# A change to a kernel

A Trainium2 kernel in raw Bass. Each change is traced through the code before it is run; then its result is given, and at the end why.

## The inputs

The reference program's inputs, by name, type and shape:

~~~text
x: float32 [8, 512, 256]
cond_1024: float32 [8, 256]
mask_BxS_bk1: bool [8, 512]
L0_cond_Wq: float32 [256, 256]
L0_cond_bq: float32 [256]
L0_cond_Wk: float32 [256, 256]
L0_cond_bk: float32 [256]
L0_cond_Wv: float32 [256, 256]
L0_cond_bv: float32 [256]
L0_cond_Wo: float32 [256, 256]
L0_cond_bo: float32 [256]
L0_cond_Wln1: float32 [256, 512]
L0_cond_bln1: float32 [512]
L0_cond_Wln2: float32 [256, 512]
L0_cond_bln2: float32 [512]
L0_cond_W1: float32 [256, 1024]
L0_cond_b1: float32 [1024]
L0_cond_W2: float32 [1024, 256]
L0_cond_b2: float32 [256]
L1_cond_W_mod: float32 [256, 1536]
L1_cond_b_mod: float32 [1536]
L1_cond_W_qkv: float32 [256, 3072]
L1_cond_W_out: float32 [1024, 256]
L1_cond_b_out: float32 [256]
L1_cond_W1: float32 [256, 1024]
L1_cond_b1: float32 [1024]
L1_cond_W2: float32 [1024, 256]
L1_cond_b2: float32 [256]
L2_cond_qkv_w: float32 [768, 256]
L2_cond_qkv_b: float32 [768]
L2_cond_proj_w: float32 [256, 256]
L2_cond_proj_b: float32 [256]
L2_cond_fc1_w: float32 [1024, 256]
L2_cond_fc1_b: float32 [1024]
L2_cond_fc2_w: float32 [256, 1024]
L2_cond_fc2_b: float32 [256]
L2_cond_ada_w: float32 [1536, 256]
L2_cond_ada_b: float32 [1536]
L3_cond_norm1_w: float32 [256]
L3_cond_norm1_b: float32 [256]
L3_cond_norm2_w: float32 [256]
L3_cond_norm2_b: float32 [256]
L3_cond_adaln1_W: float32 [256, 768]
L3_cond_adaln1_b: float32 [768]
L3_cond_adaln2_W: float32 [256, 768]
L3_cond_adaln2_b: float32 [768]
L3_cond_in_proj_W: float32 [256, 1024]
L3_cond_conv_w: float32 [512, 1, 4]
L3_cond_conv_b: float32 [512]
L3_cond_x_proj_W: float32 [512, 80]
L3_cond_dt_proj_W: float32 [16, 512]
L3_cond_dt_proj_b: float32 [512]
L3_cond_A_log: float32 [512, 32]
L3_cond_Dp: float32 [512]
L3_cond_out_proj_W: float32 [512, 256]
L3_cond_w1: float32 [256, 384]
L3_cond_w2: float32 [256, 384]
L3_cond_w3: float32 [384, 256]
~~~

## The kernel

This version passes the check below. Parts that the changes do not touch are left out, as marked.

~~~python
import concourse.bass as bass
from concourse import mybir
import math
from contextlib import ExitStack
from dataclasses import dataclass
FP32 = mybir.dt.float32
FP32R = mybir.dt.float32r
BF16 = mybir.dt.bfloat16
U8 = mybir.dt.uint8
ALU = mybir.AluOpType
ACT = mybir.ActivationFunctionType
AX = mybir.AxisListType
P = 128
B, T, D = 8, 512, 256
TT = T // P
DC = D // P
H = 16
GH = 4
NG = H // GH
MLP = 4 * D
MC = MLP // P
SPLIT = 3
Q_PART = (0, 0, 1, 1, 0, 2)
K_PART = (0, 1, 0, 1, 2, 0)
HD = 16
# ... lines 26 to 36 left out
HID = (int(2 / 3 * 2 * D) + 63) // 64 * 64
# ... lines 38 to 49 left out
    def at(self, name, n):
        return self.of[name], self.batch * self.each.get(name, 0) + n
BASE, END = 51744, 229344
# ... lines 53 to 68 left out
class First:
# ... lines 70 to 101 left out
    def transpose(self, nc, pe, ident, c, to):
        if c == 0:
            pe.wait_ge(*self.S.at("xn", TT))
        for t in range(TT):
            last = nc.tensor.transpose(to[:, t * P:(t + 1) * P], self.xn[:, t, c * P:(c + 1) * P], ident[:, :])
        last.then_inc(self.S["hT_filled"], 1)
    def modulate(self, nc, act, c, of):
        if c == 0:
            act.wait_ge(*self.S.at("cur_ahead", 1))
        act.wait_ge(*self.S.at("hT_filled", c + 1))
        nc.scalar.activation(self.hT[:, c, :], of, ACT.Identity, bias=self.cur[:, self.shift + c:self.shift + c + 1],
                             scale=self.cur[:, self.scale + c:self.scale + c + 1]).then_inc(self.S["hT"], 1)
# ... lines 114 to 120 left out
class Norm:
    def __init__(self, sb, S, ident, half, eps):
        self.S, self.ident, self.half, self.eps = S, ident, half, eps
        self.st = sb("ln_stats", [P, 2, TT, 6], FP32)
        self.mv = sb("ln_mean_var", [P, 2, TT, 2], FP32)
        self.ve = sb("ln_var_eps", [P, 2, TT], FP32)
        self.rs = sb("ln_rstd", [P, 2, TT], FP32)
        self.xn = sb("ln_xn", [P, TT, D], FP32)
# ... lines 129 to 132 left out
        S = self.S
# ... lines 134 to 139 left out
        S = self.S
# ... lines 141 to 147 left out
        S = self.S
# ... lines 149 to 154 left out
        S = self.S
# ... lines 156 to 161 left out
    def scalar(self, nc, act, n, banks, hT, cur, scale, shift):
        S = self.S
        for c in range(DC):
            act.wait_ge(*S.at("hT_filled", DC * n + c + 1))
            nc.scalar.activation(hT[:, c, :], banks[c], ACT.Identity, bias=cur[:, shift + c:shift + c + 1],
                                 scale=cur[:, scale + c:scale + c + 1]).then_inc(S["hT"], 1)
class NormAhead:
    def __init__(self, norm, consts, sb, hT, mod0, n_mod, scale, shift):
        self.norm, self.x, self.mod, self.hT = norm, consts["x"], consts["mod"], hT
        self.mod0, self.n_mod, self.scale, self.shift = mod0, n_mod, scale, shift
        self.cur = sb("cur_ahead", [P, n_mod], FP32)
# ... lines 173 to 179 left out
    def take_columns(self, nc, dve, b):
        nc.vector.tensor_copy(self.cur[:, :], self.mod[:, bass.ds(b, 1), self.mod0:self.mod0 + self.n_mod]
                              .rearrange("p b m -> p (b m)")).then_inc(self.norm.S["cur_ahead"], 1)
# ... lines 183 to 185 left out
    def scalar(self, nc, act, n, banks):
        act.wait_ge(self.norm.S["cur_ahead"], 1)
# ... lines 188 to 203 left out
class Gates:
    def __init__(self, nc, tag, sb, S, mod, columns):
        self.S, self.mod, self.columns = S, mod, columns
        self.rows = sb("gate_rows", [P, len(columns), D], FP32)
        self.dram = nc.dram_tensor(f"{tag}_gates_dram", (B, len(columns), D), FP32, kind="Internal").ap()
    def columns_out(self, sp):
        for k, column in enumerate(self.columns):
            for c in range(DC):
                sp.dma_start(self.dram[:, k, c * P:(c + 1) * P].rearrange("b p -> p b"),
                             self.mod[:, :, column + c],
                             allow_slow_non_contiguous=True).then_inc(self.S["gate_out"], 16)
    def rows_in(self, sp, b):
        if b == 0:
            sp.wait_ge(self.S["gate_out"], 16 * DC * len(self.columns))
        sp.dma_start(self.rows[:, :, :].rearrange("p k n -> p (k n)"),
                     self.dram[b].rearrange("k n -> (k n)").unsqueeze(0)
                     .broadcast_to([P, len(self.columns) * D])).then_inc(self.S["gate_rows"], 16)
def residual(nc, dve, S, banks, bias, gate, tmp, x_b, n, filled):
    steps = (bias is not None) + (gate is not None) + 1
    for k in range(2):
        done = 2 * steps * n + steps * k
# ... lines 225 to 228 left out
        for n_row, (row, op) in enumerate(rows):
            nc.vector.tensor_tensor(tmp[:, k, :, :], tmp[:, k, :, :] if n_row else y, over(row), op)\
                .then_inc(S["res"], 1)
            dve.wait_ge(*S.at("res", done + n_row + 1))
# ... lines 233 to 236 left out
def mlp_tensor(nc, pe, S, banks, hT, w1, w2, g, norm, ahead=None):
# ... lines 238 to 258 left out
def mlp_scalar(nc, act, S, banks, b1, g, func, ahead):
    for j in range(MC):
        act.wait_ge(*S.at("up_filled", j + 1))
        nc.scalar.activation(g[:, j, :], banks[2 + j % 4], func, bias=b1[:, j:j + 1]).then_inc(S["gelu"], 1)
        if j + 1 == AHEAD_AT:
            ahead()
class Modulation:
    FIRST, REST = range(0, MOD1), range(MOD1, MODS)
    def __init__(self, nc, consts, io, sb, banks):
        self.nc, self.io, self.c = nc, io, consts
        self.mod, self.ident, self.ones = consts["mod"], consts["ident"], consts["ones"]
# ... lines 270 to 282 left out
        self.done = 0
# ... lines 284 to 308 left out
    def constants(self, pool):
        nc, s_c = self.nc, self.s_consts
        nc.gpsimd.memset(self.ident[:, :], 0.0).then_inc(s_c, 1)
        pool.wait_ge(s_c, 1)
        nc.gpsimd.affine_select(out=self.ident[:, :], in_=self.ident[:, :], compare_op=ALU.not_equal, fill=1.0,
                                base=0, pattern=[[-1, P]], channel_multiplier=1).then_inc(s_c, 1)
        nc.gpsimd.memset(self.ones[:, :], 1.0).then_inc(s_c, 1)
# ... lines 316 to 320 left out
    def fill(self, pe, m):
# ... lines 322 to 336 left out
    def columns(self, dve, n, scales):
# ... lines 338 to 343 left out
        dve.wait_ge(self.s_steps, self.done)
        for col in scales:
            self.step(nc.vector.tensor_scalar(mod[:, :, col:col + DC], mod[:, :, col:col + DC], 1.0, None, ALU.add))
        dve.wait_ge(self.s_steps, self.done)
    def first_columns(self, dve):
        self.columns(dve, 0, [MOD0, MOD0 + 2 * DC])
    def rest_columns(self, dve):
# ... lines 351 to 358 left out
        dve.wait_ge(self.s_steps, self.done)
# ... lines 360 to 369 left out
def narrow_attention_layer(nc, consts, io, tag, mod0, eps, masked, pool_of, regions):
    ident, ones, mod = consts["ident"], consts["ones"], consts["mod"]
# ... lines 372 to 380 left out
    TILES = H * TT
    GT = GH * TT
    LEAD = 24
    LATER = TILES - LEAD
    SLOTS = 3 * GH
    CH = H // DC
    GATES_AT = TILES + 6
    SUMS_AT = LEAD + (NG - 1) * GT + 8
    SPREADS_AT = (SUMS_AT + 4, SUMS_AT + 6, SUMS_AT + 8)
    AHEAD_AT_UP = 7
    QK_BANKS, V_BANKS, UP_BANKS, EARLY_MAX_BANK = (7, 6, 0, 1), (2, 3), (4, 5, 2, 3), 4
    RES_STEPS = 3 if gated else 2
    STATS_AT, SCALED_AT, FILLED_AT = LEAD + 10, LEAD + 14, TILES + 2
# ... lines 394 to 398 left out
    if True:
        sb = Arena(nc, tag, regions)
        wq, wk, wv = (sb(f"w{n}", [P, DC, D], FP32) for n in "qkv")
        wo = sb("wo", [P, NG, D], FP32)
        w1 = sb("w1", [P, DC, MLP], FP32)
        w2 = sb("w2", [P, MC, D], FP32)
        bqk = sb("bqk", [P, 2 * DC], FP32)
        bv, bo, b2 = (sb(n, [P, D], FP32) for n in ("bv", "bo", "b2"))
        b1 = sb("b1", [P, MC], FP32)
        cur = sb("cur", [P, n_mod], FP32)
        qk = sb("qk", [P, 2 * DC, T], FP32)
        parts = sb("parts", [P, 2 * DC, SPLIT, T], BF16)
        qs = sb("q_stack", [k_all, H, T], BF16)
        ks = sb("k_stack", [k_all, H, T], BF16)
        va = sb("v_and_ones", [P, TT, H, 2 * HD], FP32)
        mx = sb("row_max", [P, NG, TT, GH], FP32)
        mrow = sb("max_rows", [GH, 2, T], BF16)
        probs = sb("probs", [P, SLOTS, T], FP32)
# ... lines 417 to 423 stand in the diff
        scratch = nc.dram_tensor(f"{tag}_parts_dram", (DC, 2, P, SPLIT, T), BF16, kind="Internal").ap()
        psum = consts["psum"]
        bank = [psum[:, n, :] for n in range(8)]
        RING0 = 4
        LATE_RING = (6, 0, 1)
        rows_slot = lambda gg: min(GT * (gg + 1) + 2, TILES - 1) - LEAD + gg
        late_slot = lambda n: n - LEAD + sum(n > GT * (gg + 1) + 2 for gg in range(1, NG))
# ... lines 431 to 439 stand in the diff
            "down_filled", "mlp_out", "mlp_res"], {
            "cur_ahead": 1, "stats": 2 * TT, "aggr": 2 * TT, "var_eps": 2, "rstd": 2, "xn": 2 * TT, "hT_filled": 2 * DC,
            "hT": 2 * DC, "cur": 1, "gate_rows": 16, "qk_filled": 2 * DC,
            "v_filled": 2, "qk": 2 * DC, "part1": 2 * DC, "rest": 2 * DC, "part2": 2 * DC, "part3": 2 * DC, "v": 2,
# ... lines 444 to 450 stand in the diff
        hT, hT_mlp = sb("hT", [P, DC, T], FP32), sb("hT_mlp", [P, DC, T], FP32)
        ahead = NormAhead(norm, consts, sb, hT, mod0, n_mod, scale1, shift1)
        gates = Gates(nc, tag, sb, S, mod, [mod0 + gate1, mod0 + gate2]) if gated else None
        LOADS, LATE = 6, 5 + GH
        def load(sp):
            for to, of in ((wq, "wq"), (wk, "wk"), (wv, "wv")):
                sp.dma_start(to[:, :, :], io[tag + of].rearrange("(c p) n -> p c n", p=P)).then_inc(S["load"], 16)
            sp.dma_start(bqk[:, 0:DC], io[tag + "bq"]).then_inc(S["load"], 16)
            sp.dma_start(bqk[:, DC:2 * DC], io[tag + "bk"]).then_inc(S["load"], 16)
            sp.dma_start(bv[:, :], io[tag + "bv"].unsqueeze(0).broadcast_to([P, D])).then_inc(S["load"], 16)
        def late_sync(sp):
            for to, of in ((w1, "w1"), (w2, "w2")):
                sp.dma_start(to[:, :, :], io[tag + of].rearrange("(c p) n -> p c n", p=P)).then_inc(S["late"], 16)
            for to, of in ((bo, "bo"), (b2, "b2")):
                sp.dma_start(to[:, :], io[tag + of].unsqueeze(0).broadcast_to([P, D])).then_inc(S["late"], 16)
            sp.dma_start(b1[:, :], io[tag + "b1"]).then_inc(S["late"], 16)
            if gated:
                gates.columns_out(sp)
            sp.wait_ge(*S.at("zeroed", 1))
            wo_v = io[tag + "wo"].rearrange("(g j d) n -> j d g n", j=GH, d=HD)
            for j in range(GH):
# ... lines 472 to 481 stand in the diff
        def parts_out(sp, m):
            sp.wait_ge(*S.at("part3", m + 1))
            sp.dma_start(scratch[m // 2, m % 2, :, :, :], parts[:, m, :, :]).then_inc(S[f"parts_out{m}"], 16)
        def stack_in(sp, c, which):
            stack, part = ((qs, Q_PART), (ks, K_PART))[which]
            sp.wait_ge(*S.at(f"parts_out{2 * c + which}", 16))
            for s, p_ in enumerate(part):
                of = scratch[c, which, :, p_, :].rearrange("(h d) t -> d h t", d=HD)
                sp.dma_start(stack[s * HD:(s + 1) * HD, c * CH:(c + 1) * CH, :], of).then_inc(S[f"stacks{c}"], 16)
        def max_rows_in(sp, gg, done):
            sp.wait_ge(*S.at("max_part2", done))
            for k in range(2):
                sp.dma_start(qs[k_max + k:k_max + k + 1, gg * GH:(gg + 1) * GH, :],
                             mrow[:, k, :]).then_inc(S["max_rows"], 16)
            sp.wait_ge(*S.at("max_rows", 32 * done))
# ... lines 497 to 513 left out
        def take_qk(dve, m, banks=QK_BANKS):
            if masked and m == 0:
                dve.wait_ge(*S.at("valid_in", 16))
            dve.wait_ge(*S.at("qk_filled", m + 1))
            c = m // 2
            b_col = bqk[:, (m % 2) * DC + c:(m % 2) * DC + c + 1]
            if masked and m % 2 == 0:
                nc.vector.scalar_tensor_tensor(qk[:, m, :], bank[banks[m]], b_col, pm[:, :],
                                               ALU.add, ALU.mult).then_inc(S["qk"], 1)
            else:
                nc.vector.tensor_scalar(qk[:, m, :], bank[banks[m]], b_col, None, ALU.add).then_inc(S["qk"], 1)
        def rest(dve, m):
            dve.wait_ge(*S.at("part1", m + 1))
            nc.vector.tensor_tensor(qk[:, m, :], qk[:, m, :], parts[:, m, 0, :], ALU.subtract).then_inc(S["rest"], 1)
        def part3(dve, m):
            dve.wait_ge(*S.at("part2", m + 1))
            nc.vector.tensor_tensor(parts[:, m, 2, :], qk[:, m, :], parts[:, m, 1, :],
                                    ALU.subtract).then_inc(S["part3"], 1)
        def take_v(dve, k, banks=V_BANKS):
            dve.wait_ge(*S.at("v_filled", k + 1))
# ... lines 534 to 538 left out
        def part1(act, m):
            act.wait_ge(*S.at("qk", m + 1))
            nc.scalar.activation(parts[:, m, 0, :], qk[:, m, :], ACT.Copy).then_inc(S["part1"], 1)
        def part2(act, m):
            act.wait_ge(*S.at("rest", m + 1))
            nc.scalar.activation(parts[:, m, 1, :], qk[:, m, :], ACT.Copy).then_inc(S["part2"], 1)
        def project_qk(pe, m, banks=QK_BANKS):
# ... lines 546 to 549 left out
            last.then_inc(S["qk_filled"], 1)
        def project_v(pe, k, banks=V_BANKS):
# ... lines 552 to 556 left out
            last.then_inc(S["v_filled"], 1)
        def take_max(dve, n, done):
            dve.wait_ge(*S.at("max_filled", done))
            h, t = n // TT, n % TT
            nc.vector.tensor_reduce(mx[:, h // GH, t, h % GH:h % GH + 1], max_bank(n), AX.X,
                                    ALU.max).then_inc(S["max_taken"], 1)
        def make_max_rows(dve, of, done):
            dve.wait_ge(*S.at("maxT_filled", done))
            if done > 1 or S.batch:
                dve.wait_ge(*S.at("max_rows", 32 * (done - 1)))
            nc.vector.tensor_scalar(mrow[:, 0, :], of[0:GH, :], -1.0, None, ALU.mult).then_inc(S["max_part1"], 1)
            dve.wait_ge(*S.at("max_part1", done))
# ... lines 569 to 574 left out
        def early_scores(pe, n, done):
            if n >= RING0:
                pe.wait_ge(*S.at("max_taken", done + n - RING0 + 1))
# ... lines 578 to 586 left out
        def first_sync(sp):
            valid_sync(sp, 0)
            for row in range(k_max, k_all):
                sp.dma_start(ks[row:row + 1, :, :],
                             io["ones16"].unsqueeze(1).broadcast_to([1, H, T])).then_inc(S["ones_in"], 16)
            qkv_sync(sp, 0)
            sp.wait_ge(*S.at("ones_in", 16 * (k_all - k_max)))
            max_rows_in(sp, 0, 1)
        def first_gpsimd(pool):
            nc.gpsimd.memset(va[:, :, :, HD:2 * HD], 1.0).then_inc(S["ones"], 1)
        def second_gpsimd(pool):
            norm.gpsimd(nc, pool, 1)
        def first_tensor_project(pe):
            pe.wait_ge(*S.at("load", 16 * LOADS))
# ... lines 601 to 603 left out
        def first_tensor_norm(pe):
            project_qk(pe, 2, FIRST_QK_BANKS)
            project_qk(pe, 3, FIRST_QK_BANKS)
            for k in range(2):
                pe.wait_ge(*S.at("qk", k + 1))
                project_v(pe, k, FIRST_V_BANKS)
        def second_tensor(pe):
            pe.wait_ge(*S.at("qk", 2 * DC))
# ... lines 612 to 617 left out
        def first_tensor_end(pe):
            pe.wait_ge(*S.at("max_taken", GT))
            max_transposes(pe, 0, bank[EARLY_MAX_BANK])
        def first_vector_stats(dve):
            dve.wait_ge(*S.at("load", 16 * LOADS))
# ... lines 623 to 655 left out
        def second_scalar(act):
            act.wait_ge(*S.at("cur_ahead", 2))
# ... lines 658 to 669 left out
        def alone(setup):
            with nc.Block() as block:
# ... lines 672 to 708 left out
                def _(pe):
# ... lines 710 to 715 left out
                    rest = iter(setup.REST)
# ... lines 717 to 729 left out
        def mlp_residual(pool, x_b):
            over = lambda row: row.unsqueeze(1).broadcast_to([P, 2, D])
            for k in range(2):
                done = RES_STEPS * k - 2 * RES_STEPS
                half, x_half = tmp[:, k, :, :], x_b[:, 2 * k:2 * k + 2, :]
                pool.wait_ge(*S.at("mlp_out", k - 1))
                nc.gpsimd.tensor_tensor(half, half, over(b2[:, :]), ALU.add).then_inc(S["mlp_res"], 1)
                pool.wait_ge(*S.at("mlp_res", done + 1))
                if gated:
                    nc.gpsimd.tensor_tensor(half, half, over(gates.rows[:, 1, :]), ALU.mult).then_inc(S["mlp_res"], 1)
                    pool.wait_ge(*S.at("mlp_res", done + 2))
                nc.gpsimd.tensor_tensor(x_half, x_half, half, ALU.add).then_inc(S["mlp_res"], 1)
        def sync_batch(sp, b, F):
# ... lines 743 to 745 left out
            if F:
                F.load(sp)
            if more:
                valid_sync(sp, b + 1)
            for gg in range(1, NG):
# ... lines 751 to 755 left out
            if more:
                qkv_sync(sp, b + 1)
                max_rows_in(sp, 0, NG)
            if F:
                sp.wait_ge(*S.at("oT", NG))
                F.sync(sp)
        def gpsimd_batch(pool, b, F):
# ... lines 763 to 767 left out
            if F:
                F.gpsimd_begin(pool)
                F.rstd(pool)
                pool.wait_ge(*S.at("oT", NG))
                F.gpsimd_heads(pool)
            norm.gpsimd(nc, pool, 0)
            if more2:
                norm.gpsimd(nc, pool, 1)
            if F:
                F.gpsimd(pool)
                F.gpsimd_second(pool)
        def vector_batch(dve, b, F):
            more, more2, x_b = about(b)
            def normalise(gg):
                dve.wait_ge(*S.at("oT", gg + 1))
# ... lines 783 to 790 stand in the diff
                    .then_inc(S["rec_rep"], 1)
            for n in range(LEAD, TILES + GT):
                if n < TILES:
                    take_max(dve, n, n - LEAD + 1)
                if n == CUR_AT:
                    nc.vector.tensor_copy(cur[:, :], mod[:, b, mod0:mod0 + n_mod]).then_inc(S["cur"], 1)
                if n % GT == 3 and n > LEAD:
                    make_max_rows(dve, slot_bank(rows_slot(n // GT - 1)), n // GT - 1)
                if F and n == STATS_AT:
# ... lines 800 to 815 stand in the diff
            if gated:
                dve.wait_ge(*S.at("gate_rows", 16))
            if S.batch:
                dve.wait_ge(*S.at("mlp_res", 0))
            residual(nc, dve, S, [psum[:, 2:4, 0:D], psum[:, 4:6, 0:D]], bo[:, :],
                     gates.rows[:, 0, :] if gated else None, tmp, x_b, 0, "y_filled")
            norm.stats(nc, dve, x_b, 0)
            if more:
                take_qk(dve, 1)
                rest(dve, 0)
            if F:
                F.vector_stats(dve)
# ... lines 828 to 832 left out
            if more:
                rest(dve, 1)
# ... lines 835 to 838 left out
                rest(dve, 2)
                rest(dve, 3)
# ... lines 841 to 846 left out
            if more:
                for n in range(LEAD):
                    take_max(dve, n, LATER + n + 1)
                    if n == FIRST_ROWS_AT:
                        make_max_rows(dve, bank[EARLY_MAX_BANK], NG)
            if b + 1 >= JOINED:
                residual(nc, dve, S, bank[6:8], b2[:, :], gates.rows[:, 1, :] if gated else None, tmp, x_b, 1,
# ... lines 854 to 856 left out
        def scalar_batch(act, b, F):
            more, more2, x_b = about(b)
            def head_out(gg):
                act.wait_ge(*S.at("av", TT * (gg + 1)))
                nc.scalar.activation(oT[:, gg, :], bank[7], ACT.Copy).then_inc(S["oT"], 1)
            for n in range(0, TILES, 2):
                act.wait_ge(*S.at("st_filled", n // 2 + 1))
                if n >= SLOTS:
                    act.wait_ge(*S.at("av", (n - SLOTS) // GH + 1))
                nc.scalar.activation(probs[:, n % SLOTS:n % SLOTS + 2, :], pair(n), ACT.Exp,
                                     scale=float(HD) ** -0.5).then_inc(S["exp"], 1)
# ... lines 868 to 878 left out
            act.wait_ge(*S.at("cur", 1))
# ... lines 880 to 886 left out
            for j in range(MC):
# ... lines 888 to 893 left out
                nc.scalar.activation(g[:, j, :], bank[UP_BANKS[j % 4]],
                                     ACT.Gelu_apprx_tanh if masked else ACT.Gelu,
                                     bias=b1[:, j:j + 1]).then_inc(S["gelu"], 1)
# ... lines 897 to 907 left out
        def tensor_batch(pe, b, F):
            more, more2, x_b = about(b)
            def slot_free(pe, slot):
                of = slot - len(LATE_RING)
                rows = sum(rows_slot(gg) < of for gg in range(1, NG))
                if rows + 1 < NG and rows_slot(rows + 1) == of:
                    pe.wait_ge(*S.at("max_part2", rows + 1))
                elif of >= 0 or S.batch:
                    pe.wait_ge(*S.at("max_taken", of - rows + 1))
# ... lines 917 to 921 left out
            def max_rows(gg):
                pe.wait_ge(*S.at("max_taken", GT * (gg + 1) - LEAD))
                slot_free(pe, rows_slot(gg))
                max_transposes(pe, gg, slot_bank(rows_slot(gg)))
            def scores_T(n):
                if n % GT == 0 and (n or S.batch):
                    pe.wait_ge(*S.at("max_rows", 32 * (n // GT)))
                if n >= 4:
                    pe.wait_ge(*S.at("exp", n // 2 - 1))
                for i in range(2):
                    gg, k, j = n // GT, n // GH % TT, n % GH + i
                    last = nc.tensor.matmul(pair(n)[:, i, :], ks[0:k_all, gg * GH + j, k * P:(k + 1) * P],
                                            qs[0:k_all, gg * GH + j, :], start=True, stop=True)
                last.then_inc(S["st_filled"], 1)
            def values(q):
                gg, k = q // TT, q % TT
                if k == 0 and gg:
                    pe.wait_ge(*S.at("oT", gg))
                if q == 0 and S.batch:
                    pe.wait_ge(*S.at("mlp_out", 0))
                pe.wait_ge(*S.at("exp", 2 * (q + 1)))
                for j in range(GH):
                    last = nc.tensor.matmul(bank[7][2 * HD * j:2 * HD * (j + 1), :],
# ... lines 945 to 964 stand in the diff
                last.then_inc(S["head_filled"], 1)
            def project_out(t, groups):
                for gg in groups:
                    last = nc.tensor.matmul(psum[:, 2 + t, 0:D], oT[:, gg, t * P:(t + 1) * P], wo[:, gg, :],
                                            start=(gg == 0), stop=(gg == NG - 1))
                return last
            for n in range(LEAD, TILES + GT + LEAD):
                if n < TILES:
                    late_scores(n)
                if n % GT == 2 and LEAD < n < TILES + GT:
                    max_rows(n // GT - 1)
                m = n - LEAD - 1
                if m >= 0 and m % 2 == 0 and m < TILES:
                    scores_T(m)
                if F and n == FILLED_AT:
                    pe.wait_ge(*S.at("max_taken", LATER))
# ... lines 981 to 992 stand in the diff
                        values(q)
            pe.wait_ge(*S.at("exp", TILES // 2))
            pe.wait_ge(*S.at("oT_norm", NG - 1))
            if b == 0:
# ... lines 997 to 1003 stand in the diff
            if more:
                project_qk(pe, 0)
            pe.wait_ge(*S.at("oT_norm", NG))
            for t in range(TT):
                last = project_out(t, (NG - 1,))
                if t % 2:
                    last.then_inc(S["y_filled"], 1)
            if more:
                for m in range(1, 2 * DC):
                    project_qk(pe, m)
                pe.wait_ge(*S.at("res", 1))
                project_v(pe, 0)
# ... lines 1016 to 1023 left out
            for j in range(MC):
# ... lines 1025 to 1029 left out
                for c in range(DC):
                    last = nc.tensor.matmul(bank[UP_BANKS[j % 4]], w1[:, c, j * P:(j + 1) * P],
                                            hT_mlp[:, c, :], start=(c == 0), stop=(c == DC - 1))
                last.then_inc(S["up_filled"], 1)
                if j + 1 == MC and more2:
                    pe.wait_ge(*S.at("qk", 2 * DC))
# ... lines 1036 to 1041 left out
            if more:
                pe.wait_ge(*S.at("qk", 2 * DC))
            early = 0
            for t in range(TT):
                for j in range(MC):
                    last = nc.tensor.matmul(bank[6 + t // 2][:, (t % 2) * D:(t % 2 + 1) * D],
                                            g[:, j, t * P:(t + 1) * P], w2[:, j, :],
# ... lines 1049 to 1051 left out
                    if t and more:
# ... lines 1053 to 1057 left out
                        if early == FIRST_ROWS_AT:
                            pe.wait_ge(*S.at("max_taken", LATER + GT))
# ... lines 1060 to 1096 left out
def wide_attention_layer(nc, consts, io, tag, mod0, eps, pool_of, regions):
    ident, ones, mod, x = consts["ident"], consts["ones"], consts["mod"], consts["x"]
    shift1, scale1, gate1, shift2, scale2, gate2 = (k * DC for k in range(6))
    n_mod = 6 * DC
    PAIRS = H // 2
    UNITS = PAIRS * TT
    LEAD = 2
    EARLY = UNITS - LEAD
    RING = 4
    SLOTS = 4
# ... lines 1107 to 1113 left out
    RES_STEPS = 3
    if True:
        sb = Arena(nc, tag, regions)
        wq, wk, wv = (sb(f"w{n}", [P, DC, INNER1], FP32) for n in "qkv")
        wo = sb("wo", [P, PAIRS, D], FP32)
        w1 = sb("w1", [P, DC, MLP], FP32)
        w2 = sb("w2", [P, MC, D], FP32)
        bo, b2 = (sb(n, [P, D], FP32) for n in ("bo", "b2"))
        b1 = sb("b1", [P, MC], FP32)
        cur = sb("cur", [P, n_mod], FP32)
        qT, kT = sb("qT", [P, RING, T], FP32), sb("kT", [P, RING, T], FP32)
        v = sb("v", [P, RING // 2, TT, 2 * P], FP32)
        neg_max, sums, rec = (sb(n, [P, SLOTS, 2], FP32) for n in ("neg_max", "sums", "rec"))
        probs = sb("probs", [P, SLOTS, 2, T], FP32)
        probs_T = sb("probs_T", [P, 2, 2, TT, T], FP32)
        oT = sb("oT", [P, PAIRS, T], FP32)
        g = sb("g", [P, MC, T], FP32)
        tmp = sb("res_tmp", [P, 2, 2, D], FP32)
        psum = consts["psum"]
        bank = [psum[:, n, :] for n in range(8)]
        S = Semaphores(pool_of, LN_SEMS + [
            "load", "late", "cur", "gate_out", "gate_rows", "proj_filled", "proj", "st_filled", "neg_max", "exp", "rec",
            "normed", "tr_filled0", "tr_filled1", "probs_T0", "probs_T1", "av", "oT", "y_filled", "res", "up_filled",
            "gelu", "down_filled"], {
            "cur_ahead": 1, "stats": 2 * TT, "aggr": 2 * TT, "var_eps": 2, "rstd": 2, "xn": 2 * TT, "hT_filled": 2 * DC,
            "hT": 2 * DC, "cur": 1, "gate_rows": 16, "proj_filled": PROJ, "proj": PROJ,
# ... lines 1140 to 1143 left out
        hT, hT_mlp = sb("hT", [P, DC, T], FP32), sb("hT_mlp", [P, DC, T], FP32)
# ... lines 1145 to 1149 left out
        def load(sp):
            for to, of in ((wq, "wq"), (wk, "wk"), (wv, "wv")):
                sp.dma_start(to[:, :, :], io[tag + of].rearrange("(c p) n -> p c n", p=P)).then_inc(S["load"], 16)
        def late_sync(sp):
            for to, of in ((wo, "wo"), (w1, "w1"), (w2, "w2")):
                sp.dma_start(to[:, :, :], io[tag + of].rearrange("(c p) n -> p c n", p=P)).then_inc(S["late"], 16)
            for to, of in ((bo, "bo"), (b2, "b2")):
                sp.dma_start(to[:, :], io[tag + of].unsqueeze(0).broadcast_to([P, D])).then_inc(S["late"], 16)
            sp.dma_start(b1[:, :], io[tag + "b1"]).then_inc(S["late"], 16)
# ... lines 1159 to 1192 left out
        def exponential(u):
            for j in range(2):
                nc.scalar.activation(probs[:, u % SLOTS, j, :], bank[QK + 2 * (u % 2) + j], ACT.Exp,
                                     bias=neg_max[:, u % SLOTS, j:j + 1],
                                     accum_out=sums[:, u % SLOTS, j:j + 1]).then_inc(S["exp"], 1)
        def reciprocal(u):
            nc.vector.reciprocal(rec[:, u % SLOTS, :], sums[:, u % SLOTS, :]).then_inc(S["rec"], 1)
# ... lines 1200 to 1204 left out
        def first_tensor_project(pe):
            pe.wait_ge(*S.at("load", 16 * 3))
# ... lines 1207 to 1215 left out
        def first_vector_down(dve):
# ... lines 1217 to 1219 left out
            for u in range(LEAD):
                dve.wait_ge(*S.at("exp", 2 * (u + 1)))
# ... lines 1222 to 1230 left out
        def first_gpsimd(pool):
            for u in range(LEAD):
                pool.wait_ge(*S.at("rec", u + 1))
# ... lines 1234 to 1245 left out
        def sync_batch(sp, b, F):
# ... lines 1247 to 1253 left out
            if F:
                sp.wait_ge(*S.at("proj", IN_LOOP))
                F.load(sp)
                sp.wait_ge(*S.at("oT", PAIRS))
                F.sync(sp)
        def gpsimd_batch(pool, b, F):
            more, n_mlp, x_b = about(b)
            for i in range(EARLY):
# ... lines 1262 to 1265 left out
                pool.wait_ge(*S.at("rec", i + 1))
                normalise(i + LEAD)
            norm.gpsimd(nc, pool, n_mlp)
            if more:
                for i in range(EARLY, UNITS):
                    pool.wait_ge(*S.at("rec", i + 1))
                    normalise(i - EARLY)
            if F:
                pool.wait_ge(*S.at("oT", PAIRS))
# ... lines 1275 to 1277 left out
        def vector_batch(dve, b, F):
            more, n_mlp, x_b = about(b)
            nc.vector.tensor_copy(cur[:, :], mod[:, bass.ds(b, 1), mod0:mod0 + n_mod]
                                  .rearrange("p b m -> p (b m)")).then_inc(S["cur"], 1)
# ... lines 1282 to 1284 left out
            def sums_inverted(i):
                dve.wait_ge(*S.at("exp", 2 * (i + 1)))
# ... lines 1287 to 1306 left out
            dve.wait_ge(*S.at("gate_rows", 16))
# ... lines 1308 to 1323 left out
        def scalar_batch(act, b, F):
            more, n_mlp, x_b = about(b)
            def heads_out(pair):
                act.wait_ge(*S.at("av", pair + 1))
                nc.scalar.activation(oT[:, pair, :], bank[PV], ACT.Copy).then_inc(S["oT"], 1)
# ... lines 1329 to 1334 left out
            for u in range(UNITS):
# ... lines 1336 to 1348 left out
                if u in AHEAD_AT_UNIT and more:
                    c = AHEAD_AT_UNIT.index(u)
                    act.wait_ge(*S.at("cur_ahead", 1))
                    act.wait_ge(*S.at("hT_filled", c + 1))
                    nc.scalar.activation(hT[:, c, :], bank[PROJ_BANK], ACT.Identity,
                                         bias=ahead.cur[:, shift1 + c:shift1 + c + 1],
                                         scale=ahead.cur[:, scale1 + c:scale1 + c + 1]).then_inc(S["hT"], 1)
# ... lines 1356 to 1362 left out
            act.wait_ge(*S.at("cur", 1))
# ... lines 1364 to 1368 left out
            for j in range(MC):
# ... lines 1370 to 1372 left out
                nc.scalar.activation(g[:, j, :], bank[UP_BANKS[j % 4]], ACT.Gelu,
                                     bias=b1[:, j:j + 1]).then_inc(S["gelu"], 1)
# ... lines 1375 to 1381 left out
        def tensor_batch(pe, b, F):
# ... lines 1383 to 1393 left out
            def values(pair, k):
                if k == 0:
# ... lines 1396 to 1399 left out
                    if pair:
                        pe.wait_ge(*S.at("oT", pair))
# ... lines 1402 to 1404 left out
                if k == TT - 1:
                    last.then_inc(S["av"], 1)
# ... lines 1407 to 1411 left out
            for u in range(UNITS):
                pair, t = u // TT, u % TT
                if u < EARLY:
                    if u >= LEAD or S.batch:
                        pe.wait_ge(*S.at("exp", 2 * (u - LEAD + 1)))
# ... lines 1417 to 1448 left out
            pe.wait_ge(*S.at("oT", PAIRS - 2))
            if b == 0:
                pe.wait_ge(*S.at("late", 16 * 6))
# ... lines 1452 to 1459 left out
            pe.wait_ge(*S.at("oT", PAIRS))
# ... lines 1461 to 1545 left out
def mamba_layer(nc, consts, io, tag, mod0, eps, store, pool_of, regions):
    ident, ones, mod, x = consts["ident"], consts["ones"], consts["mod"], consts["x"]
# ... lines 1548 to 1555 left out
    RES_STEPS = 2
# ... lines 1557 to 1573 left out
    if True:
        sb = Arena(nc, tag, regions)
# ... lines 1576 to 1579 left out
        w1, w2 = sb("w1", [P, DC, HID], FP32), sb("w2", [P, DC, HID], FP32)
# ... lines 1581 to 1585 left out
        cur = sb("cur", [P, n_mod], FP32)
# ... lines 1587 to 1593 left out
        S = Semaphores(pool_of, LN_SEMS + [
            "zeroed", "load", "load_a", "a_neg", "gather", "late", "cur", "gate_out", "gate_rows", "pads", "in_filled", "in_taken", "tap0", "taps", "xs",
            "dc_filled", "dc", "bT_filled", "bT", "c_out", "dt_filled", "dt", "y_first", "y_init", "dtx",
            "dtxT_filled", "dtxT", "zero", "c_rep", "dtxB", "dtxB_pool", "decay", "bx_filled", "scan",
            "hc", "hc_last", "norm_bias", "mlp_add", "y_sum", "combine", "gated", "y_filled", "res", "up_filled", "silu", "prod",
            "down_filled"], {
# ... lines 1600 to 1611 left out
        bank = [psum[:, n, :] for n in range(8)]
# ... lines 1613 to 1621 left out
        hT = sb("hT", [P, DC, T], FP32)
# ... lines 1623 to 1625 left out
        hT_mlp = sb("hT_mlp", [P, DC, T], FP32)
        tmp = sb("res_tmp", [P, 2, 2, D], FP32)
# ... lines 1628 to 1641 left out
        def load(sp):
# ... lines 1643 to 1736 left out
        def between_vector(dve, x_end, nxt, combine_last):
# ... lines 1738 to 1748 left out
            if end:
                dve.wait_ge(*S.at("gate_rows", 16))
# ... lines 1751 to 1783 left out
        def between_scalar(act, end, begin, nxt):
            if begin and end:
                ahead.scalar(nc, act, 0, bank[0:DC])
                act.wait_ge(*S.at("cur", 1))
# ... lines 1788 to 1790 left out
            elif end:
                act.wait_ge(*S.at("cur", 1))
# ... lines 1793 to 1981 left out
        def first_tensor_project(pe):
            pe.wait_ge(*S.at("load", 16 * LOADS))
# ... lines 1984 to 2062 left out
        def vector_batch(dve, b):
# ... lines 2064 to 2086 left out
            for i in range(UNITS):
# ... lines 2088 to 2096 left out
                if i == RESIDUAL_AFTER[1]:
                    nc.vector.tensor_copy(cur[:, :], mod[:, b, mod0:mod0 + n_mod]).then_inc(S["cur"], 1)
# ... lines 2099 to 2148 left out
        def tensor_batch(pe, b):
            begin, x_of_b = about(b)
            def fill(i):
# ... lines 2152 to 2190 left out
            if b == 0:
                pe.wait_ge(*S.at("late", 16 * 4))
# ... lines 2193 to 2249 left out
    "l3_dtw": lambda a: a["L3_cond_dt_proj_W"], "l3_dtb": lambda a: _columns(a["L3_cond_dt_proj_b"]),
    "l3_alog": lambda a: _by_group(a["L3_cond_A_log"]), "l3_dp": lambda a: _columns(a["L3_cond_Dp"]),
    "l3_wout": lambda a: a["L3_cond_out_proj_W"], "l3_w1": lambda a: a["L3_cond_w1"],
    "l3_w2": lambda a: a["L3_cond_w2"], "l3_w3": lambda a: a["L3_cond_w3"],
}
def _columns(v):
    return v.reshape(-1, P).T
def _by_group(a_log):
    a = a_log.reshape(IC, 2, HB, NS // NJ, NJ)
    return a.transpose(4, 2, 3, 0, 1).reshape(P, NS // NJ * IC * 2)
def _join(axis, *arrays):
    import numpy as np
# ... lines 2262 to 2269 stand in the diff
    (81472, 81536, "neg_max sums"),
    (81536, 97920, "wq wk"),
    (97920, 102016, "ln_xn"),
    (102016, 211424, "qT kT v probs probs_T oT g gate_rows rec"),
    (211424, 215520, "hT"),
    (215520, 219648, "hT_mlp"),
    (219648, 229344, "wv ln_stats ln_mean_var ln_var_eps ln_rstd cur_ahead cur bo"),
]
REGIONS2 = [
    (51744, 81440, "w1 w2 wo rec_rep bo"),
    (81536, 93824, "wq wk wv hT bqk bv cur_ahead"),
    (93824, 97920, "ln_xn"),
    (97920, 102016, "res_tmp"),
    (102016, 118400, "parts hT_mlp"),
    (118400, 126592, "oT"),
# ... lines 2285 to 2291 stand in the diff
    (51744, 81440, "silu_z y w1 w2 w3 wout"),
    (81440, 81536, "conv_w conv_b"),
    (81536, 93824, "win xproj dtw"),
    (93824, 126592, "dt_rep"),
    (126592, 147104, "c_rep h"),
    (126592, 142976, "xs"),
    (147136, 159424, "decay"),
    (147136, 159424, "x_padded"),
    (159424, 180128, "dtx_T b_T gate_rows a_neg gather dtb dp cur mid_stats mid_mean_var mid_var_eps mid_rstd mid_bias"),
    (180128, 196512, "hc"),
    (180128, 196512, "dt"),
    (196544, 229312, "dtx_B"),
    (196544, 212928, "hT_mlp res_tmp hid"),
    (212928, 219648, "dt_and_c gate_diag"),
    (219648, 227840, "ln_xn hT"),
    (228224, 228608, "ln_stats ln_mean_var ln_var_eps ln_rstd cur_ahead"),
]
def program(nc, io, out):
    for name, dt, rows in (("valid", FP32, B), ("valid16", BF16, B), ("bar16", BF16, B), ("ones16", BF16, 1)):
        io[name] = nc.dram_tensor(f"{name}_dram", (rows, T), dt, kind="Internal").ap()
    with ExitStack() as ctx:
        sb = lambda n, s, d: ctx.enter_context(nc.sbuf_tensor(n, s, d))
        consts = {"x": sb("x_sb", [P, B, TT, D], FP32), "ident": sb("ident", [P, P], FP32),
                  "ones": sb("ones", [P, P], FP32), "mod": sb("mod", [P, B, MODS], FP32),
# ... lines 2316 to 2318 left out
        consts["psum"] = ctx.enter_context(nc.psum_tensor("psum", [P, 8, T], FP32))
        first0, alone0, body0 = narrow_attention_layer(nc, consts, io, "l0_", MOD0, 1e-5, False, pools[0], REGIONS0)
# ... lines 2321 to 2352 left out
~~~

## The check

Each version is built for the chip and then run in the instruction-level simulator with its race detector on. The run must end, and the outputs must be finite and agree with the reference within bounds. A version can fail by a data race, a semaphore race, a deadlock, NaN or inf, wrong values, a read of memory that it has not written, or a refusal by the build. The simulator fills memory that was never written with NaN and refuses most reads of bytes that still belong to an earlier tile. The race detector takes semaphore waits and drains, with what follows from them, as order. Queue order serves between TensorE's matmuls and transposes, except in the row-tile case below; on another engine it does not order a compute instruction's write after an earlier compute instruction's read, whatever the distance. It also counts as data races, when nothing orders them, two engines on one PSUM bank and 32-partition quadrant, reads included; two matmuls from different row tiles of one tiling mode into one bank and quadrant; and two Pool instructions in which different Q7 cores both read or both write the same 16 partitions, the cores being counted from each operand's start partition. A wait on an engine's compute instruction covers its earlier compute instructions. Most reads of SBUF or PSUM bytes last written under another tensor's name are refused, padding included.

## Change 1, to the kernel above

~~~diff
--- before.py
+++ after.py
@@ -417,7 +417,6 @@
         oT = sb("oT", [P, NG, T], FP32)
         rec = sb("rec", [P, NG, TT, GH], FP32)
         rec_rep = sb("rec_rep", [P, NG, TT, GH, 2 * HD], FP32)
-        sel_sum = sb("sel_sum", [P, GH], FP32)
         g = sb("g", [P, MC, T], FP32)
         tmp = sb("res_tmp", [P, 2, 2, D], FP32)
         pm = sb("q_valid", [P, T], FP32) if masked else None
@@ -431,9 +430,10 @@
         slot_bank = lambda slot: bank[LATE_RING[slot % len(LATE_RING)]]
         max_bank = lambda n: bank[n % RING0] if n < LEAD else slot_bank(late_slot(n))
         pair = lambda n: psum[:, 4 - 2 * (n // 2 % 2):6 - 2 * (n // 2 % 2), :]
-        sum_cols = lambda gg: bank[6][:, gg * TT * GH:(gg + 1) * TT * GH]
+        SUM_BANKS = (6, 0, 1, 6)
+        sum_cols = lambda gg: bank[SUM_BANKS[gg]].rearrange("p (t j r) -> p t j r", t=TT, r=2 * HD)[:, :, :, HD]
         S = Semaphores(pool_of, LN_SEMS + [
-            "load", "ones", "ones_in", "zeroed", "sel", "late", "cur", "gate_out", "gate_rows", "qk_filled", "v_filled", "qk", "part1", "rest", "part2",
+            "load", "ones", "ones_in", "zeroed", "late", "cur", "gate_out", "gate_rows", "qk_filled", "v_filled", "qk", "part1", "rest", "part2",
             "part3", "v", "parts_out0", "parts_out1", "parts_out2", "parts_out3", "stacks0", "stacks1", "valid_in",
             "mask_in", "max_filled", "max_taken", "maxT_filled", "max_part1", "max_part2", "max_rows", "st_filled",
             "exp", "av", "oT", "sum_filled", "rec", "rec_rep", "head_filled", "oT_norm", "y_filled", "res", "up_filled", "gelu",
@@ -444,7 +444,7 @@
             "parts_out0": 16, "parts_out1": 16, "parts_out2": 16, "parts_out3": 16, "stacks0": 16 * 2 * len(Q_PART),
             "stacks1": 16 * 2 * len(Q_PART), "valid_in": 16, "mask_in": 32, "max_filled": TILES, "max_taken": TILES,
             "maxT_filled": NG, "max_part1": NG, "max_part2": NG, "max_rows": 32 * NG, "st_filled": TILES // 2,
-            "exp": TILES // 2, "av": TT * NG, "oT": NG, "sum_filled": 2, "rec": 2, "rec_rep": 2, "head_filled": NG,
+            "exp": TILES // 2, "av": TT * NG, "oT": NG, "sum_filled": NG, "rec": NG, "rec_rep": 2, "head_filled": NG,
             "oT_norm": NG, "y_filled": 2, "res": 2 * RES_STEPS, "up_filled": MC, "gelu": MC, "down_filled": 2,
             "mlp_out": 2, "mlp_res": 2 * RES_STEPS})
         norm = Norm(sb, S, ident, consts["half"], eps)
@@ -472,10 +472,6 @@
                 sp.dma_start(wo[j * 2 * HD:j * 2 * HD + HD, :, :], wo_v[j]).then_inc(S["late"], 16)
         def late_gpsimd(pool):
             nc.gpsimd.memset(wo[:, :, :], 0.0).then_inc(S["zeroed"], 1)
-            nc.gpsimd.memset(sel_sum[:, :], 0.0).then_inc(S["sel"], 1)
-            pool.wait_ge(*S.at("sel", 1))
-            nc.gpsimd.affine_select(out=sel_sum[:, :], in_=sel_sum[:, :], compare_op=ALU.not_equal, fill=1.0,
-                                    base=-HD, pattern=[[-2 * HD, GH]], channel_multiplier=1).then_inc(S["sel"], 1)
         def valid_sync(sp, b):
             if masked:
                 sp.dma_start(pm[:, :], io["valid"][bass.ds(b, 1), :].broadcast_to([P, T])).then_inc(S["valid_in"], 16)
@@ -783,8 +779,11 @@
                 dve.wait_ge(*S.at("head_filled", gg + 1))
                 nc.vector.tensor_tensor(oT[:, gg, :], oT[:, gg, :], bank[gg % 2],
                                         ALU.mult).then_inc(S["oT_norm"], 1)
-            def spread_rec(groups, done):
-                dve.wait_ge(*S.at("rec", done))
+            def invert_sums(gg):
+                dve.wait_ge(*S.at("sum_filled", gg + 1))
+                nc.vector.reciprocal(rec[:, gg, :, :], sum_cols(gg)).then_inc(S["rec"], 1)
+            def spread_rec(groups):
+                dve.wait_ge(*S.at("rec", groups.stop))
                 nc.vector.tensor_copy(rec_rep[:, groups, :, :, :].rearrange("p g t j r -> p (g t j) r"),
                                       rec[:, groups, :, :].rearrange("p g t j -> p (g t j)").unsqueeze(2)
                                       .broadcast_to([P, (groups.stop - groups.start) * TT * GH, 2 * HD]))\
@@ -800,16 +799,13 @@
                     F.stats(dve)
                 if F and n == SCALED_AT:
                     F.scaled(dve)
-            dve.wait_ge(*S.at("sum_filled", 1))
-            nc.vector.reciprocal(rec[:, 0:NG - 1, :, :].rearrange("p g t j -> p (g t j)"),
-                                 bank[6][:, 0:(NG - 1) * TT * GH]).then_inc(S["rec"], 1)
-            spread_rec(slice(0, NG - 1), 1)
+            for gg in range(NG - 1):
+                invert_sums(gg)
+            spread_rec(slice(0, NG - 1))
             for gg in range(NG - 1):
                 normalise(gg)
-            dve.wait_ge(*S.at("sum_filled", 2))
-            nc.vector.reciprocal(rec[:, NG - 1, :, :].rearrange("p t j -> p (t j)"),
-                                 sum_cols(NG - 1)).then_inc(S["rec"], 1)
-            spread_rec(slice(NG - 1, NG), 2)
+            invert_sums(NG - 1)
+            spread_rec(slice(NG - 1, NG))
             normalise(NG - 1)
             if more:
                 take_qk(dve, 0)
@@ -945,20 +941,16 @@
                                             va[:, k, gg * GH + j, :], probs[:, (GH * q + j) % SLOTS, :],
                                             start=(k == 0), stop=(k == TT - 1))
                 last.then_inc(S["av"], 1)
-            def sums(groups):
-                pe.wait_ge(*S.at("oT", groups[-1] + 1))
-                for gg in groups:
-                    for t in range(TT):
-                        last = nc.tensor.matmul(sum_cols(gg)[:, t * GH:(t + 1) * GH],
-                                                oT[:, gg, t * P:(t + 1) * P], sel_sum[:, :],
-                                                start=True, stop=True)
+            def sums(gg):
+                pe.wait_ge(*S.at("oT", gg + 1))
+                for t in range(TT):
+                    last = nc.tensor.transpose(bank[SUM_BANKS[gg]][:, t * P:(t + 1) * P], oT[:, gg, t * P:(t + 1) * P],
+                                               ident[:, :])
                 last.then_inc(S["sum_filled"], 1)
             def spread(gg):
                 pe.wait_ge(*S.at("rec_rep", 1 if gg < NG - 1 else 2))
                 if gg >= 2:
                     pe.wait_ge(*S.at("oT_norm", gg - 1))
-                else:
-                    pe.wait_ge(*S.at("max_taken", LATER))
                 for t in range(TT):
                     rows = rec_rep[:, gg, t, :, :].rearrange("p j r -> p (j r)")
                     last = nc.tensor.transpose(bank[gg % 2][:, t * P:(t + 1) * P], rows, ident[:, :])
@@ -981,12 +973,12 @@
                     F.transposes(nc, pe, ident, bank[0:DC])
                 if n == SUMS_AT:
                     pe.wait_ge(*S.at("max_part2", NG - 1))
-                    if b == 0:
-                        pe.wait_ge(*S.at("sel", 2))
-                    sums(range(NG - 1))
+                    pe.wait_ge(*S.at("max_taken", LATER))
+                    if F:
+                        pe.wait_ge(*F.S.at("hT", DC))
+                    for gg in range(NG - 1):
+                        sums(gg)
                 if n in SPREADS_AT:
-                    if F and n == SPREADS_AT[0]:
-                        pe.wait_ge(*F.S.at("hT", DC))
                     spread(SPREADS_AT.index(n))
                 if m > 2 * GH and m % (2 * GH) == 3 and m < TILES + GH:
                     for q in (m // GH - 2, m // GH - 1):
@@ -997,7 +989,7 @@
                 pe.wait_ge(*S.at("late", 16 * LATE))
             project_out(0, range(NG - 1))
             pe.wait_ge(*S.at("rec", 1))
-            sums((NG - 1,))
+            sums(NG - 1)
             for t in range(1, TT):
                 project_out(t, range(NG - 1))
             spread(NG - 1)
@@ -2262,8 +2254,9 @@
     return np.concatenate(arrays, axis=axis)
 LAYERS = 4
 BODY_SEMS = 60
-REGIONS0 = [(BASE, END, "wq wk wv wo w1 w2 bqk bv bo b2 b1 cur qk parts q_stack k_stack v_and_ones row_max max_rows probs oT "
-                        "rec rec_rep sel_sum g res_tmp ln_stats ln_mean_var ln_var_eps ln_rstd ln_xn hT hT_mlp cur_ahead")]
+REGIONS0 = [(BASE, 186528, "wq wk wv wo w1 w2 bqk bv bo b2 b1 cur qk parts q_stack k_stack v_and_ones row_max max_rows probs oT "
+                        "rec rec_rep"),
+            (186528, END, "g res_tmp ln_stats ln_mean_var ln_var_eps ln_rstd ln_xn hT hT_mlp cur_ahead")]
 REGIONS_SETUP = [(145280, 202912, "mod_w mod_bias mod_norm_w mod_norm_b mod_cT mod_silu_cT mask_u8 mask_f32 mask_bf16 mask_bar ones_bf16")]
 REGIONS1 = [
     (51744, 81472, "wo w1 w2 b2 b1 res_tmp"),
@@ -2285,7 +2278,7 @@
     (126592, 169856, "q_stack k_stack v_and_ones row_max max_rows"),
     (169856, 211424, "probs g"),
     (211424, 213472, "q_valid"),
-    (213472, 219648, "ln_stats ln_mean_var ln_var_eps ln_rstd cur gate_diag gate_rows b2 b1 sel_sum rec"),
+    (213472, 219648, "ln_stats ln_mean_var ln_var_eps ln_rstd cur gate_diag gate_rows b2 b1 rec"),
     (219648, 227840, "qk"),
 ]
 REGIONS3 = [
~~~

### Trace

1. The diff, hunk by hunk.
 - The `sel_sum` allocation goes.
 - `sum_cols(gg)` becomes a strided view of `bank[SUM_BANKS[gg]]`, banks (6, 0, 1, 6), column HD of each 32. The semaphore `sel` goes.
 - The per-batch counts of `sum_filled` and `rec` rise from 2 to NG = 4.
 - Pool's `sel_sum` memset, its wait and its affine_select go.
 - DVE gains `invert_sums(gg)`, and `spread_rec` now waits on `groups.stop`.
 - DVE's tail calls three inversions, one spread, three normalises, then the last group.
 - PE's `sums(gg)` becomes four transposes of `oT`. `spread` loses its `max_taken` wait.
 - At SUMS_AT the `max_taken` and `F.S` `hT` waits move ahead of the sums, and the `sel` wait goes.
 - The late call becomes `sums(NG - 1)`.
 - REGIONS0 is split at 186528, and REGIONS2 drops `sel_sum`.

2. Does the transposed layout hold the sums where `sum_cols` looks? `va` is `[P, TT, H, 2 * HD]` with ones in HD:2*HD, so `values` writes bank 7 rows 32j..32j+31, and row 32j+16 is the sum. ACT copies the whole bank into `oT[:, gg, :]`, so all 128 rows are written. The transpose of chunk t puts row q in column t*128+q. The view `p (t j r)` with t=4, r=32 gives j=4, and index HD picks t*128+32j+16. The old selector had `base=-HD, pattern=[[-2 * HD, GH]]`, which is also row 32j+16. Result `[P,4,4]` matches `rec[:, gg, :, :]`. The operands are fp32 SBUF into fp32 PSUM, 128 by 128, like the transposes in `spread`; a strided fp32 PSUM read by DVE is legal by the Trainium skill's PSUM page. Values agree.

3. Do the four transposes in one bank disturb each other? The PSUM page says `first_mm` clears bits, not data, and four transposes packed in one bank are fine since nothing accumulates. Columns are disjoint. The same shape already appears in `spread`.

4. Counts. Per batch PE increments `sum_filled` 3+1 = 4 and DVE increments `rec` 3+1 = 4, matching NG. `spread_rec(slice(0,3))` waits rec 3; `slice(3,4)` waits rec 4. `rec_rep` stays at 2. Batch offsets in `at` follow the same table.

5. Bank 6, 0 and 1 at SUMS_AT. LEAD=24, GT=16, TILES=64, LATER=40, SUMS_AT=24+48+8=80, spreads at 84, 86, 88. Late maxima use the ring (6,0,1); their readers are DVE reductions, and `max_taken` 40 covers all of them. Max rows use slots 34-24+1=11, 50-24+2=28, 63-24+3=42, modulo 3 giving banks 1, 0, 6. DVE calls `make_max_rows` at n=35, 51, 67 with done 1, 2, 3, and PE waits `max_part2` 3. F's transposes at n=66 fill banks 0 and 1, read by ACT; `F.S.at("hT", DC)` now stands before `sums`. All three previous users of the new banks are ordered before the writes.

6. Does `spread(0)` overwrite bank 0 while DVE still inverts gg=1 from it? `spread(0)` waits `rec_rep` 1, whose copy follows `dve.wait_ge(*S.at("rec", groups.stop))` with 3. So banks 6, 0 and 1 have all been read. `spread(1)` goes into bank 1 under the same wait. `spread(2)` waits oT_norm 1 for bank 0, `spread(3)` waits oT_norm 2 for bank 1. The removed `max_taken` wait is now earlier in PE's queue.

7. During inversions, is another engine on the same bank? From n=80 to 84 PE writes pairs in banks 2 to 5 and values in bank 7; inversion of bank 6 may overlap transposes into 0 or 1, which are different banks. Each inversion waits `sum_filled` gg+1, attached to the fourth transpose of that group. No shared bank.

8. The last group: PE waits `rec` 1, then writes bank 6. Formerly rec 1 meant one reciprocal of all three groups; now it means gg=0 only, and gg=0 is exactly the bank 6 reader. Then `spread(3)` waits rec_rep 2, which follows rec 4, before `project_qk(1)` takes bank 6. `project_qk(0)` uses bank 7. Sufficient.

9. `rec` reuse across batches: the next batch's reciprocal writes what `tensor_copy` read. DVE queue order does not serve here. The chain is copy, `rec_rep`, PE's wait in `spread`, `head_filled`, DVE's wait in `normalise`; the last copy is covered by head_filled 4. In-place `oT` writes by `normalise` likewise follow `head_filled`, which covers PE's earlier sum reads.

10. Can the moved `hT` wait deadlock? At n=80, m=55, so PE has issued scores up to m=54; formerly the wait stood at n=84, after m=58. A modulate on ACT placed after exp of tile 56 or 58 would now wait on PE for ever. ACT's placement (lines 868-878) is left out. The inputs are filled at n=66, m=41, which leaves seven score pairs, 42 to 54, before the wait. On DVE, nothing printed between the loop and the first `sum_filled` wait serves F, and `F.scaled` is at n=38. The `oT` 3 wait was already at n=80; values 10 and 11 are issued at m=51, n=76. No printed line shows a cycle, though ACT's position remains unseen.

11. Removed `sel` waits. PE's wait on `sel` 2 protected only `sel_sum` on the printed lines; `late` still orders `wo`, through `zeroed`.

12. REGIONS0 in bytes: weights 6144+4096+8192+8192, bqk 16, row biases 3072, b1 32, cur 32 if ungated, qk 8192, parts 12288, stacks 32768, va 8192, row_max 256, max_rows 2048, probs 24576, oT 8192, rec 256, rec_rep 8192: 134736. The region has 186528-51744 = 134784. With 32-byte padding bqk adds 16, so 134752, leaving exactly 32, the old `sel_sum` slot. Hence `g` and later tensors keep their addresses. The second region needs 33120 of 42816. In REGIONS2 `rec`, allocated before `sel_sum`, keeps its address, and `ln_stats` to `ln_rstd` and `gate_rows`, allocated after it, move 32 bytes down; each group of `rec` is written by its reciprocal before the spread reads it.

13. Weighing. No printed access is left unordered, and the layout and counts agree. The riskiest access is the transposes into banks 0 and 1, closed by `pe.wait_ge(*F.S.at("hT", DC))` with `max_taken` and `max_part2`. The remaining risk is the unseen ACT position of F's modulate. The forecast is a pass.

Verdict before the run: it passes the check (chance of passing: 86 in 100).

### Result

The version passed the check. It also gave the right result on a Trainium2 chip.

## Why change 1 passed

A near version read memory that it had not written, or went out of bounds:

~~~text
RuntimeError: Attempt to read data for sbuf tensor l1__hT_108 (id: 70) accessed memory that's potentially conflicting with
  - l0__hT_mlp_80 (line 65, 
~~~

From that version to this one:

~~~diff
--- before.py
+++ after.py
@@ -2255,6 +2255,7 @@
 LAYERS = 4
 BODY_SEMS = 60
-REGIONS0 = [(BASE, END, "wq wk wv wo w1 w2 bqk bv bo b2 b1 cur qk parts q_stack k_stack v_and_ones row_max max_rows probs oT "
-                        "rec rec_rep g res_tmp ln_stats ln_mean_var ln_var_eps ln_rstd ln_xn hT hT_mlp cur_ahead")]
+REGIONS0 = [(BASE, 186528, "wq wk wv wo w1 w2 bqk bv bo b2 b1 cur qk parts q_stack k_stack v_and_ones row_max max_rows probs oT "
+                        "rec rec_rep"),
+            (186528, END, "g res_tmp ln_stats ln_mean_var ln_var_eps ln_rstd ln_xn hT hT_mlp cur_ahead")]
 REGIONS_SETUP = [(145280, 202912, "mod_w mod_bias mod_norm_w mod_norm_b mod_cT mod_silu_cT mask_u8 mask_f32 mask_bf16 mask_bar ones_bf16")]
 REGIONS1 = [
~~~

It could most easily have broken in layer 0's addresses. Removing `sel_sum` takes 32 bytes from in front of `g`. The near version packs everything from `BASE` in one region, so `g` and all that follows slide down by 32.

The new line `(186528, END, "g res_tmp ln_stats ...` pins them. Adding 16384 + 4096 + 192 + 64 + 32 + 32 + 4096 puts layer 0's `hT` at 211424 and its `hT_mlp` at 215520. Those are the starts of `(211424, 215520, "hT")` and `(215520, 219648, "hT_mlp")` in `REGIONS1`.

In the near version layer 0's `hT_mlp` starts at 215488, so it covers the last 32 bytes of layer 1's `hT`. `First.modulate` fills layer 1's `hT` ahead, while layer 0 is still in its own batch. The MLP input of layer 0 then likely overwrites those bytes.

The message names this pair: the read of `l1__hT_108` conflicts with `l0__hT_mlp_80`. The deciding rule is the check's refusal of bytes last written under another tensor's name. The overlap itself follows from the code's region tables. What the near version does on a chip: not run.

The PSUM reuse holds too: `max_taken`, `max_part2` and `F.S` `hT` waits precede the transposes.

The trace in hindsight. The forecast was right. Step 12 decided it: 134736 bytes plus 16 of padding leave 32 of 134784, so `g` and the later tensors keep their addresses; both totals, and the 33120, recount correctly.

It did not go on to compare those addresses with `REGIONS1`, where layer 0's `hT` and `hT_mlp` meet 211424 and 215520, and step 13 looked for the main risk in the PSUM banks instead.

The padding and the ungated `cur` in step 12 rested on left-out lines; the match with `REGIONS1` supports both. The doubt of step 10, about the unseen place of the ahead modulate on ACT, is settled: the run ended, with no deadlock.

To carry over. When a buffer is removed from a packed SBUF region, compute the new start of each buffer behind it and compare it with the fixed regions of the next layer, whose data is written ahead while this layer still runs.
